# A change to a kernel

A Trainium2 kernel in raw Bass. Each change is traced through the code before it is run; then its result is given, and at the end why.

## The inputs

The reference program's inputs, by name, type and shape:

~~~text
L0_attn_x: float32 [4, 1024, 256]
L0_attn_Wq: float32 [256, 1024]
L0_attn_Wk: float32 [256, 1024]
L0_attn_Wv: float32 [256, 1024]
L0_attn_W_pre_th: float32 [16, 16]
L0_attn_W_post_th: float32 [16, 16]
L0_attn_mem_k: float32 [16, 4, 64]
L0_attn_mem_v: float32 [16, 4, 64]
L0_attn_head_scale_params: float32 [1, 16, 1, 1]
L0_attn_Wg: float32 [256, 1024]
L0_attn_bg: float32 [1024]
L0_attn_Wo: float32 [1024, 256]
L0_ffn_W_fc: float32 [1024, 256]
L0_ffn_ln_w: float32 [1024]
L0_ffn_ln_b: float32 [1024]
L0_ffn_W_proj: float32 [256, 1024]
~~~

## The kernel

This version passes the check below. Parts that the changes do not touch are left out, as marked.

~~~python
import math
import numpy as np
import concourse.bass as bass
import concourse.mybir as mybir
from contextlib import ExitStack
B, N, DIM = 4, 1024, 256
H, DH = 16, 64
MEM, TOPK = 4, 64
HID = 1024
P = 128
DC = DIM // P
FC = HID // P
HP = H // 2
INNER = H * DH
MACRO = 512
U = N // MACRO
TT = MACRO // P
IB = N // P
R8 = P // H
TPB = P // R8
TPH = TPB // 2
JW = MEM + N
FFN_W = DC * HID + FC * (DIM + 1) + 2 * DIM
LN_EPS = 1e-5
Q_EPS = 1e-6
L2_EPS = 1e-12
QK_SCALE = 10.0
NEG = float(np.finfo(np.float32).min)
MASKED = -2.0 ** 40
DRING = 2
RING = 6
FAST_IB = 1
DAMP = (0.95, 0.65)
SMALL = 2.0 ** -50
F32 = mybir.dt.float32
ALU = mybir.AluOpType
ACT = mybir.ActivationFunctionType
def width(ib):
    return MEM + P * (ib + 1)
def pieces(n):
    k = -(-n // 512)
    cuts = [n * i // k for i in range(k + 1)]
    return list(zip(cuts[:-1], cuts[1:]))
def semaphores(nc, ctx, prefix, names, keep=()):
    made = {name: [ctx.enter_context(nc.semaphore(f"{prefix}_{name}{i}")) for i in range(count)]
            for name, count in names.items()}
    rounds = [sem for name, sems in made.items() if name not in keep for sem in sems]
    ends = {name: ctx.enter_context(nc.semaphore(f"{prefix}_{name}")) for name in ("arrive", "go", "passed")}
    return {"rounds": rounds, **ends, **{name: sems if len(sems) > 1 else sems[0] for name, sems in made.items()}}
def end_round(s, eng, b, leader=False):
    eng.drain().then_inc(s["arrive"], 1)
    if leader:
        eng.wait_ge(s["arrive"], 5 * (b + 1))
        eng.sem_inc(s["passed"], 1)
        for sem in s["rounds"]:
            eng.sem_clear(sem)
        eng.sem_inc(s["go"], 1)
    eng.wait_ge(s["go"], b + 1)
    eng.sem_inc(s["passed"], 1)
def ffn_buffers(nc, ctx, tag):
    def sb(name, shape):
        return ctx.enter_context(nc.sbuf_tensor(f"{tag}_{name}", shape, F32))
    b = {}
    b["x"] = sb("x", [P, 2, TT, DIM])
    b["xn"] = sb("xn", [P, TT, DIM])
    b["xnT"] = sb("xnT", [P, DC, MACRO])
    b["gT"] = sb("gT", [P, FC, MACRO])
    b["g2T"] = sb("g2T", [P, FC, MACRO])
    b["bn"] = sb("bn", [P, TT, 6])
    b["mv"] = sb("mv", [P, TT, 2])
    b["std"] = sb("std", [P, TT])
    b["rstd"] = sb("rstd", [P, TT])
    b["st"] = sb("st", [P, TT, 2])
    b["nv"] = sb("nv", [P, TT])
    b["nmu"] = sb("nmu", [P, TT])
    b["hstd"] = sb("hstd", [P, TT])
    b["hrstd"] = sb("hrstd", [P, TT])
    b["t1"] = sb("t1", [P, TT, DIM])
    b["t2"] = sb("t2", [P, TT, DIM])
    return b
FFN_SEMS = dict(gsum=1, x_in=2, stat=1, std=1, xn=1, tr=1, xnT=1, hid=1, gelu=1, sq=1, g_used=1,
                out=1, hstat=1, hstd=1, res=1, stored=2, link=1)
QKV_SEMS = dict(proj=1, square=1, ssq=1, norm=1, qk=1, qk_st=2, gate=1, sig=1, gs=1, g_st=2, val=1, v_out=1,
                v_st=2)
def build(nc, x, Wq, Wk, Wv, pre_th, post_th, mem_kT, mem_v, hs_col, Wg, bg_col, Wo, WfcT, lnw_col, lnb_col, WpT,
          ident_c, blocks_c, delta_c, mask_c, guess_c, out):
    def dram(name, shape):
        return nc.dram_tensor(name, shape, F32, kind="Internal").ap()
# ... lines 89 to 96 left out
    with ExitStack() as top:
        def sb(name, shape):
            return top.enter_context(nc.sbuf_tensor(name, shape, F32))
        ps = [top.enter_context(nc.psum_tensor(f"bank{i}", [P, 512], F32)) for i in range(8)]
# ... lines 101 to 104 left out
        with ExitStack() as ctx:
            ffn_w = ctx.enter_context(nc.sbuf_tensor("ffn_w1", [P, FFN_W], F32))
            blocks = ctx.enter_context(nc.sbuf_tensor("blocks", [P, P], F32))
            weights_setup(nc, ps, ident, blocks, ones, ffn_w, wd, eps, ident_c, blocks_c, WfcT, WpT, lnw_col, lnb_col)
            token_stage(nc, (ps, ident, ones, ffn_w, eps), "a", x, x1d,
                        qkv=(blocks, Wq, Wk, Wv, Wg, bg_col, hs_col, mem_kT, mkT, qd, kd, vd, gd))
        attention(nc, ps, mkT, ones, qd, kd, gd, vd, x1d, x2d, sd, pre_th, post_th, mem_v, Wo, delta_c, mask_c,
                  guess_c)
        with ExitStack() as ctx:
            ffn_w = ctx.enter_context(nc.sbuf_tensor("ffn_w2", [P, FFN_W], F32))
            token_stage(nc, (ps, ident, ones, ffn_w, eps), "c", x2d, out, wd=wd)
def ffn_views(ffn_w):
    a = DC * HID
    b = a + FC * (DIM + 1)
    return (ffn_w[:, 0:a].rearrange("p (c f) -> p c f", c=DC), ffn_w[:, a:b].rearrange("p (c f) -> p c f", c=FC),
            ffn_w[:, b:b + DIM], ffn_w[:, b + DIM:b + 2 * DIM])
def weights_setup(nc, ps, ident, blocks, ones, ffn_w, wd, eps, ident_c, blocks_c, WfcT, WpT, lnw_col, lnb_col):
    Wfc, Wp, Bsum, Csum = ffn_views(ffn_w)
    with ExitStack() as ctx:
        def sb(name, shape):
            return ctx.enter_context(nc.sbuf_tensor(name, shape, F32))
        raw = sb("w_raw", [P, 2, HID * DC])
        absw = sb("w_abs", [P, 2, HID * DC])
        asum = sb("w_asum", [P, 2])
        thr = sb("w_thr", [P, 2])
        nthr = sb("w_nthr", [P, 2])
        neg = sb("w_neg", [P, 2, HID * DC])
        tern = sb("w_tern", [P, HID * DC])
        wb = sb("w_b", [P, FC, DIM])
        lnw = sb("lnw", [P, FC])
# ... lines 135 to 138 left out
        def _(sp):
            sp.dma_start(raw[:, 0, :].rearrange("p (c f) -> p c f", c=DC),
                         WfcT.rearrange("(c p) f -> p c f", p=P)).then_inc(s["load"], 16)
            sp.dma_start(raw[:, 1, :].rearrange("p (c f) -> p c f", c=FC),
                         WpT.rearrange("(c p) f -> p c f", p=P)).then_inc(s["load"], 16)
            sp.dma_start(lnw[:], lnw_col).then_inc(s["load"], 16)
            sp.dma_start(lnb[:], lnb_col).then_inc(s["load"], 16)
            sp.dma_start(ident[:], ident_c).then_inc(s["load"], 16)
            sp.dma_start(blocks[:], blocks_c).then_inc(s["load"], 16)
            sp.wait_ge(s["done"], 2)
            sp.dma_start(wd, ffn_w[:]).then_inc(s["kept"], 16)
            sp.wait_ge(s["kept"], 16)
        @block.scalar
        def _(act):
            act.wait_ge(s["load"], 96)
            for i in range(2):
                nc.scalar.activation(absw[:, i, :], raw[:, i, :], ACT.Abs,
                                     accum_out=asum[:, i:i + 1]).then_inc(s["asum"], 1)
        @block.tensor
        def _(pe):
            pe.wait_ge(s["ones"], 1)
            pe.wait_ge(s["asum"], 2)
            nc.tensor.matmul(ps[0][:, 0:2], ones[:], asum[:], start=True, stop=True).then_inc(s["tot"], 1)
            pe.wait_ge(s["wp"], 2)
            for c in range(FC):
                nc.tensor.matmul(ps[1][:, 0:DIM], ones[:], Wp[:, c, 0:DIM], start=(c == 0), stop=(c == FC - 1))
            for c in range(FC):
                last = nc.tensor.matmul(ps[2][:, 0:DIM], ones[:], wb[:, c, :], start=(c == 0), stop=(c == FC - 1))
            last.then_inc(s["sums"], 1)
        @block.vector
        def _(dve):
            count = [0]
            def link(ins):
                count[0] += 1
                ins.then_inc(s["link"], 1)
                dve.wait_ge(s["link"], count[0])
# ... lines 175 to 182 left out
            for i in range(2):
                link(nc.vector.tensor_scalar(neg[:, i, :], raw[:, i, :], nthr[:, i:i + 1], None, ALU.is_lt))
            nc.vector.scalar_tensor_tensor(out=ffn_w[:, 0:DC * HID], in0=raw[:, 0, :],
                                           scalar=thr[:, 0:1], in1=neg[:, 0, :], op0=ALU.is_gt, op1=ALU.subtract)
            link(nc.vector.scalar_tensor_tensor(out=tern[:], in0=raw[:, 1, :], scalar=thr[:, 1:2], in1=neg[:, 1, :],
# ... lines 188 to 196 left out
def token_stage(nc, consts, tag, src, dst, qkv=None, wd=None):
    ps, ident, ones, ffn_w, eps = consts
    Wfc, Wp, Bsum, Csum = ffn_views(ffn_w)
    with ExitStack() as ctx:
        def sb(name, shape):
            return ctx.enter_context(nc.sbuf_tensor(name, shape, F32))
        f = ffn_buffers(nc, ctx, tag)
        X, xn, xnT, gT, g2T = f["x"], f["xn"], f["xnT"], f["gT"], f["g2T"]
        LNS = 2 if qkv else 1
        names = dict(FFN_SEMS, ffn_w=1)
        if qkv:
            names.update(QKV_SEMS)
            names.update(dict(w_in=1, memk=1, mem=1))
        s = semaphores(nc, ctx, tag, names, keep=("w_in", "memk", "mem", "ffn_w"))
        if qkv:
            blocks, Wq_d, Wk_d, Wv_d, Wg_d, bg_col, hs_col, mem_kT, mkT, qd, kd, vd, gd = qkv
            W4 = sb("W4", [P, 4, DC, INNER])
            bg = sb("bg", [P, HP])
            hs = sb("hs", [P, HP])
# ... lines 216 to 219 left out
            rt = sb("rt", [P, 2, MACRO])
            rr = sb("rr", [P, 2, MACRO])
            ri = sb("ri", [P, 2, MACRO])
            qn = sb("qn", [P, 2, MACRO])
            sg = sb("sg", [P, 2, MACRO])
            gs = sb("gs", [P, 2, MACRO])
            vo = sb("vo", [P, 2, MACRO])
        QC = 2 * HP
        VC = TT * (INNER // 512)
        QB = (0, 1, 4, 5)
        block = ctx.enter_context(nc.Block())
        @block.sync
        def _(sp):
            if not qkv:
                sp.dma_start(ffn_w[:], wd).then_inc(s["ffn_w"], 16)
            if qkv:
                for i, w in enumerate((Wq_d, Wk_d, Wv_d, Wg_d)):
                    sp.dma_start(W4[:, i, :, :], w.rearrange("(c p) n -> p c n", p=P)).then_inc(s["w_in"], 16)
                sp.dma_start(bg[:], bg_col).then_inc(s["w_in"], 16)
                sp.dma_start(hs[:], hs_col).then_inc(s["w_in"], 16)
                sp.dma_start(mraw[:], mem_kT).then_inc(s["w_in"], 16)
            with sp.Fori(0, B) as b:
                for u in range(U):
                    if u == 0:
                        for v in range(U):
                            sp.dma_start(X[:, v], src[b, v * MACRO:(v + 1) * MACRO].rearrange(
                                "(t p) d -> p t d", p=P)).then_inc(s["x_in"][v], 16)
                    sp.wait_ge(s["res"], (u + 1) * TT)
                    sp.dma_start(dst[b, u * MACRO:(u + 1) * MACRO].rearrange("(t p) d -> p t d", p=P),
                                 X[:, u]).then_inc(s["stored"][u], 16)
                    if qkv:
                        tok = slice(u * MACRO, (u + 1) * MACRO)
                        for c in range(QC):
                            sp.wait_ge(s["qk"], u * QC + c + 1)
                            sp.dma_start((qd if c < HP else kd)[b, :, c % HP, tok],
                                         qn[:, c % 2, :]).then_inc(s["qk_st"][c % 2], 16)
                            if c % 2 == 1:
                                v = c // 2
                                sp.wait_ge(s["v_out"], u * VC + v + 1)
                                t, h = v // 2, v % 2
                                sp.dma_start(vd[b, u * MACRO + t * P:u * MACRO + (t + 1) * P,
                                                h * 512:(h + 1) * 512],
                                             vo[:, v % 2, :]).then_inc(s["v_st"][v % 2], 16)
                        for c in range(HP):
                            sp.wait_ge(s["gs"], u * HP + c + 1)
                            sp.dma_start(gd[b, :, c, tok], gs[:, c % 2, :]).then_inc(s["g_st"][c % 2], 16)
                for v in range(U):
                    sp.wait_ge(s["stored"][v], 16)
                if qkv:
                    for v in range(2):
                        sp.wait_ge(s["qk_st"][v], 16 * U * QC // 2)
                        sp.wait_ge(s["g_st"][v], 16 * U * HP // 2)
                        sp.wait_ge(s["v_st"][v], 16 * U * VC // 2)
                end_round(s, sp, b, leader=True)
        @block.tensor
        def _(pe):
            if not qkv:
                pe.wait_ge(s["ffn_w"], 16)
            if qkv:
                pe.wait_ge(s["w_in"], 112)
                pe.wait_ge(s["memk"], 1)
                nc.tensor.matmul(ps[3][:, 0:HP * MEM], blocks[:], msq[:], start=True, stop=True).then_inc(s["memk"], 1)
            with pe.Fori(0, B) as b:
                for u in range(U):
                    n = u
                    def turn(k):
                        pe.wait_ge(s["xn"], (n * LNS + k + 1) * TT)
                        for c in range(DC):
                            for t in range(TT):
                                last = nc.tensor.transpose(ps[c][:, t * P:(t + 1) * P],
                                                           xn[:, t, c * P:(c + 1) * P], ident[:])
                        last.then_inc(s["tr"], 1)
                        pe.wait_ge(s["xnT"], (n * LNS + k + 1) * DC)
                    turn(0)
                    for h in range(FC):
                        if h >= 2:
                            pe.wait_ge(s["gelu"], n * FC + h - 1)
                        for c in range(DC):
                            last = nc.tensor.matmul(ps[2 + h % 2][:], Wfc[:, c, h * P:(h + 1) * P], xnT[:, c, :],
                                                    start=(c == 0), stop=(c == DC - 1))
                        last.then_inc(s["hid"], 1)
                    pe.wait_ge(s["gelu"], (n + 1) * FC)
                    for t in range(TT):
                        for h in range(FC):
                            nc.tensor.matmul(ps[4 + t][:, 0:DIM + 1], gT[:, h, t * P:(t + 1) * P], Wp[:, h, :],
                                             start=(h == 0), stop=(h == FC - 1))
                        if t == 0:
                            pe.wait_ge(s["gsum"], n + 1)
                        nc.tensor.matmul(ps[4 + t][:, DIM + 1:DIM + 2], g2T[:, 0, t * P:(t + 1) * P], ones[:, 0:1],
                                         start=True, stop=True).then_inc(s["out"], 1)
                    if not qkv:
                        continue
                    turn(1)
                    for c in range(QC + 1):
                        if c < QC:
                            if c >= 4:
                                pe.wait_ge(s["qk"], n * QC + c - 3)
                            for k in range(DC):
                                last = nc.tensor.matmul(ps[QB[c % 4]][:],
                                                        W4[:, c // HP, k, (c % HP) * P:(c % HP + 1) * P],
                                                        xnT[:, k, :], start=(k == 0), stop=(k == DC - 1))
                            last.then_inc(s["proj"], 1)
                        if c >= 1:
                            pe.wait_ge(s["square"], n * QC + c)
                            if c >= 3:
                                pe.wait_ge(s["norm"], n * QC + c - 2)
                            nc.tensor.matmul(ps[2 + (c - 1) % 2][:], blocks[:], sq[:, (c - 1) % 2, :], start=True,
                                             stop=True).then_inc(s["ssq"], 1)
                        if c < QC and c % 2 == 1:
                            v = c // 2
                            t, h = v // 2, v % 2
                            if v >= 2:
                                pe.wait_ge(s["v_out"], n * VC + v - 1)
                            for k in range(DC):
                                last = nc.tensor.matmul(ps[6 + v % 2][:], xnT[:, k, t * P:(t + 1) * P],
                                                        W4[:, 2, k, h * 512:(h + 1) * 512], start=(k == 0),
                                                        stop=(k == DC - 1))
                            last.then_inc(s["val"], 1)
                    for c in range(HP):
                        if c < 2:
                            pe.wait_ge(s["v_out"], (n + 1) * VC)
                        else:
                            pe.wait_ge(s["sig"], n * HP + c - 1)
                        for k in range(DC):
                            last = nc.tensor.matmul(ps[6 + c % 2][:], W4[:, 3, k, c * P:(c + 1) * P], xnT[:, k, :],
                                                    start=(k == 0), stop=(k == DC - 1))
                        last.then_inc(s["gate"], 1)
                    pe.wait_ge(s["qk"], (n + 1) * QC)
                end_round(s, pe, b)
        @block.scalar
        def _(act):
            if qkv:
                act.wait_ge(s["w_in"], 112)
                nc.scalar.activation(msq[:], mraw[:], ACT.Square).then_inc(s["memk"], 1)
                act.wait_ge(s["memk"], 2)
                nc.scalar.activation(mrt[:], ps[3][:, 0:HP * MEM], ACT.Sqrt).then_inc(s["memk"], 1)
            with act.Fori(0, B) as b:
                for u in range(U):
                    n = u
                    def norm(k):
                        act.wait_ge(s["stat"], (n * LNS + k + 1))
                        nc.scalar.activation(f["std"][:], f["mv"][:, :, 1], ACT.Sqrt,
                                             bias=eps[:, 0:1]).then_inc(s["std"], 1)
                        act.wait_ge(s["tr"], n * LNS + k + 1)
                        for c in range(DC):
                            nc.scalar.activation(xnT[:, c, :], ps[c][:], ACT.Copy).then_inc(s["xnT"], 1)
                    norm(0)
                    for h in range(FC):
                        act.wait_ge(s["hid"], n * FC + h + 1)
                        nc.scalar.activation(gT[:, h, :], ps[2 + h % 2][:], ACT.Gelu).then_inc(s["gelu"], 1)
                    act.wait_ge(s["hstat"], n + 1)
                    nc.scalar.activation(f["hstd"][:], f["nv"][:], ACT.Sqrt, bias=eps[:, 0:1],
                                         scale=-1.0).then_inc(s["hstd"], 1)
                    if not qkv:
                        continue
                    norm(1)
                    for c in range(QC + 1):
                        if c < QC:
                            act.wait_ge(s["proj"], n * QC + c + 1)
                            if c >= 2:
                                act.wait_ge(s["ssq"], n * QC + c - 1)
                            nc.scalar.activation(sq[:, c % 2, :], ps[QB[c % 4]][:], ACT.Square).then_inc(s["square"], 1)
                        if c >= 1:
                            act.wait_ge(s["ssq"], n * QC + c)
                            if c >= 3:
                                act.wait_ge(s["qk"], n * QC + c - 2)
                            nc.scalar.activation(rt[:, (c - 1) % 2, :], ps[2 + (c - 1) % 2][:],
                                                 ACT.Sqrt).then_inc(s["norm"], 1)
                        if c < QC and c % 2 == 1:
                            v = c // 2
                            act.wait_ge(s["val"], n * VC + v + 1)
                            if v >= 2:
                                act.wait_ge(s["v_st"][v % 2], 16 * (n * (VC // 2) + v // 2))
                            nc.scalar.activation(vo[:, v % 2, :], ps[6 + v % 2][:], ACT.Copy).then_inc(s["v_out"], 1)
                    act.wait_ge(s["v_st"][0], 16 * (n + 1) * (VC // 2))
                    act.wait_ge(s["v_st"][1], 16 * (n + 1) * (VC // 2))
                    for c in range(HP):
                        act.wait_ge(s["gate"], n * HP + c + 1)
                        if c >= 2:
                            act.wait_ge(s["gs"], n * HP + c - 1)
                        nc.scalar.activation(sg[:, c % 2, :], ps[6 + c % 2][:], ACT.Sigmoid,
                                             bias=bg[:, c:c + 1]).then_inc(s["sig"], 1)
                end_round(s, act, b)
        @block.gpsimd
        def _(pool):
            with pool.Fori(0, B) as b:
                for u in range(U):
                    n = u
                    for h in range(FC):
                        pool.wait_ge(s["gelu"], n * FC + h + 1)
                        nc.gpsimd.tensor_tensor(g2T[:, h, :], gT[:, h, :], gT[:, h, :], ALU.mult).then_inc(s["sq"], 1)
                    if not qkv:
                        continue
                    for c in range(HP):
                        pool.wait_ge(s["sig"], n * HP + c + 1)
                        if c >= 2:
                            pool.wait_ge(s["g_st"][c % 2], 16 * (n * (HP // 2) + c // 2))
                        nc.gpsimd.tensor_scalar(gs[:, c % 2, :], sg[:, c % 2, :], hs[:, c:c + 1], None,
                                                ALU.mult).then_inc(s["gs"], 1)
                    pool.wait_ge(s["g_st"][0], 16 * (n + 1) * (HP // 2))
                    pool.wait_ge(s["g_st"][1], 16 * (n + 1) * (HP // 2))
                end_round(s, pool, b)
        @block.vector
        def _(dve):
            count = [0]
            def link(ins):
                count[0] += 1
                ins.then_inc(s["link"], 1)
                dve.wait_ge(s["link"], count[0])
            if not qkv:
                dve.wait_ge(s["ffn_w"], 16)
            if qkv:
                dve.wait_ge(s["memk"], 3)
                nc.vector.tensor_scalar(mrt[:], mrt[:], L2_EPS, None, ALU.max).then_inc(s["mem"], 1)
                dve.wait_ge(s["mem"], 1)
                nc.vector.reciprocal(msq[:], mrt[:]).then_inc(s["mem"], 1)
                dve.wait_ge(s["mem"], 2)
                nc.vector.tensor_tensor(mkT[:], mraw[:], msq[:], ALU.mult)
            with dve.Fori(0, B) as b:
                for u in range(U):
                    n = u
                    def norm(k):
                        for t in range(TT):
                            link(nc.vector.bn_stats(f["bn"][:, t, :], X[:, u, t, :]))
                            link(nc.vector.bn_aggr(f["mv"][:, t, :], f["bn"][:, t, :]))
                        dve.sem_inc(s["stat"], 1)
                        dve.wait_ge(s["std"], n * LNS + k + 1)
                        link(nc.vector.reciprocal(f["rstd"][:], f["std"][:]))
                        for t in range(TT):
                            nc.vector.tensor_scalar(xn[:, t, :], X[:, u, t, :], f["mv"][:, t, 0:1],
                                                    f["rstd"][:, t:t + 1], ALU.subtract, ALU.mult).then_inc(s["xn"], 1)
                    dve.wait_ge(s["x_in"][u], 16)
                    norm(0)
                    for h in range(1, FC):
                        dve.wait_ge(s["sq"], n * FC + h + 1)
                        last = nc.vector.tensor_tensor(g2T[:, 0, :], g2T[:, 0, :], g2T[:, h, :], ALU.add)
                        if h < FC - 1:
                            link(last)
                    last.then_inc(s["gsum"], 1)
                    for t in range(TT):
                        dve.wait_ge(s["out"], n * TT + t + 1)
                        link(nc.vector.tensor_scalar(f["st"][:, t, :], ps[4 + t][:, DIM:DIM + 2], 1.0 / HID, None,
                                                     ALU.mult))
                    link(nc.vector.tensor_scalar(f["nmu"][:], f["st"][:, :, 0], -1.0, None, ALU.mult))
                    link(nc.vector.tensor_tensor(f["nv"][:], f["st"][:, :, 0], f["st"][:, :, 0], ALU.mult))
                    nc.vector.tensor_tensor(f["nv"][:], f["nv"][:], f["st"][:, :, 1],
                                            ALU.subtract).then_inc(s["hstat"], 1)
                    dve.wait_ge(s["hstd"], n + 1)
                    link(nc.vector.reciprocal(f["hrstd"][:], f["hstd"][:]))
                    for t in range(TT):
                        link(nc.vector.scalar_tensor_tensor(out=f["t1"][:, t], in0=Bsum, scalar=f["nmu"][:, t:t + 1],
                                                            in1=ps[4 + t][:, 0:DIM], op0=ALU.mult, op1=ALU.add))
                        link(nc.vector.scalar_tensor_tensor(out=f["t2"][:, t], in0=f["t1"][:, t],
                                                            scalar=f["hrstd"][:, t:t + 1], in1=Csum,
                                                            op0=ALU.mult, op1=ALU.add))
                        nc.vector.scalar_tensor_tensor(out=X[:, u, t], in0=f["t2"][:, t], scalar=0.5,
                                                       in1=X[:, u, t], op0=ALU.mult, op1=ALU.add).then_inc(s["res"], 1)
                    dve.wait_ge(s["res"], (n + 1) * TT)
                    if qkv:
                        norm(1)
                        for c in range(QC):
                            dve.wait_ge(s["norm"], n * QC + c + 1)
                            link(nc.vector.tensor_scalar(rr[:, c % 2, :], rt[:, c % 2, :], L2_EPS, None, ALU.max))
                            link(nc.vector.reciprocal(ri[:, c % 2, :], rr[:, c % 2, :]))
                            if c >= 2:
                                dve.wait_ge(s["qk_st"][c % 2], 16 * (n * (QC // 2) + c // 2))
                            nc.vector.scalar_tensor_tensor(out=qn[:, c % 2, :], in0=ps[QB[c % 4]][:],
                                                           scalar=QK_SCALE if c < HP else 1.0, in1=ri[:, c % 2, :],
                                                           op0=ALU.mult, op1=ALU.mult).then_inc(s["qk"], 1)
                        dve.wait_ge(s["qk_st"][0], 16 * (n + 1) * (QC // 2))
                        dve.wait_ge(s["qk_st"][1], 16 * (n + 1) * (QC // 2))
                end_round(s, dve, b)
def attention(nc, ps, mkT, ones, qd, kd, gd, vd, x1d, x2d, sd, pre_th, post_th, mem_v, Wo_d, delta_c, mask_c,
              guess_c):
    S = IB * TPB
    MPC = [len(pieces(width(s // TPB))) for s in range(S)]
    MCUM = [sum(MPC[:s]) for s in range(S + 1)]
    HPC = [len(pieces(width(k // H))) for k in range(IB * H)]
    HCUM = [sum(HPC[:k]) for k in range(IB * H + 1)]
    HSTEPS = 12
    HEADS = [range(H * t // HSTEPS, H * (t + 1) // HSTEPS) if t < HSTEPS else range(0) for t in range(TPB)]
    PG = [-(-(s // TPB + 1) // 4) + 1 for s in range(S)]
    PCUM = [sum(PG[:s]) for s in range(S + 1)]
    SNR = 2
    G0 = 4
    def score_slot(k):
        if k < H:
            return k // G0 % SNR, k % G0 * width(0), k // G0 // SNR
        return k % SNR, 0, H // G0 // SNR + (k - H) // SNR
    FAST = FAST_IB * TPB
    SHARE = IB // 2 * TPB
    SQ = [(i - FAST + 1 if i >= FAST and k == 0 else 0) for i in range(S) for k in range(MPC[i])]
    TWO = IB // 2 - 1
    ATO = [(TWO + 1) * (hb % 2) if hb // 2 < TWO else 0 for hb in range(2 * IB)]
    with ExitStack() as ctx:
        def sb(name, shape, dt=F32):
            return ctx.enter_context(nc.sbuf_tensor(name, shape, dt))
        kT = sb("kT", [P, HP, JW])
        V = sb("V", [P, IB, INNER])
        vm = sb("vm", [MEM, INNER])
        qT = sb("qT", [P, 2, HP, P])
        gT = sb("gateT", [P, HP, P])
        Sn = sb("Sn", [P, SNR, JW])
        Sg = sb("Sg", [P, DRING, JW])
        D = sb("D", [P, RING, JW])
        SG = sb("SG", [P, 2, JW])
        W = sb("W", [P, 2, JW])
        junk = sb("junk", [P, JW], mybir.dt.bfloat16)
        E = sb("E", [P, 2, JW])
        AT = sb("AT", [P, IB + 1, H, P // 2])
        UT = sb("UT", [P, HP, P])
        Wo = sb("Wo", [P, HP, DIM])
# ... lines 532 to 559 left out
        s = semaphores(nc, ctx, "t", dict(c_in=1, kpre=1, konst=1, k_in=IB, v_in=IB, q_in=2, g_in=1, mem_k=1, s_ps=1, s_sb=1,
                                    s_st=SNR, sg_in=DRING, mixed=1, d_raw=1, d_ok=1, rmax=1, nm=1, exp=1, sums=1, nt0=1, nt1=1, nt2=1,
                                    cnt1=1, cnt2=1, cnt3=1, prep=1, side=1, v=1, pick=1, vk=1, bad=1, any=1, flag=1, prob=1,
                                    link=1, general=1, chain=1,
                                    rinv=1, kr=1, post=1, at=1, av=1, ut=1, y=1, x_in=2, x_ok=1,
                                    x_st=2), keep=("c_in", "kpre", "konst", "general"))
        block = ctx.enter_context(nc.Block())
        @block.sync
        def _(sp):
# ... lines 569 to 577 left out
            with sp.Fori(0, B) as b:
                def keys(ib):
                    r = slice(ib * P, (ib + 1) * P)
                    sp.dma_start(kT[:, :, MEM + ib * P:MEM + (ib + 1) * P], kd[b, :, :, r]).then_inc(s["k_in"][ib], 16)
                    if ib >= 2:
                        sp.wait_ge(s["s_ps"], HCUM[H * (ib - 1)])
                    sp.dma_start(qT[:, ib % 2], qd[b, :, :, r]).then_inc(s["q_in"][ib % 2], 16)
                def late(ib):
                    r = slice(ib * P, (ib + 1) * P)
                    sp.dma_start(V[:, ib, :], vd[b, r, :]).then_inc(s["v_in"][ib], 16)
                    if ib >= 1:
                        sp.wait_ge(s["ut"], 2 * ib)
                    sp.dma_start(gT[:], gd[b, :, :, r]).then_inc(s["g_in"], 16)
                    if ib >= 2:
                        sp.wait_ge(s["x_ok"], ib - 1)
                    sp.dma_start(x1[:, ib % 2], x1d[b, r, :]).then_inc(s["x_in"][ib % 2], 16)
                def store(ib, h):
                    k = ib * H + h
                    n = width(ib)
                    if ib == 0:
                        sp.wait_ge(s["s_sb"], HCUM[k + G0])
                        slot = score_slot(k)[0]
                        sp.dma_start(sd[0, h:h + G0, :, 0:n].rearrange("h r n -> r h n"),
                                     Sn[:, slot, 0:G0 * n].rearrange("p (h n) -> p h n", h=G0)).then_inc(
                                         s["s_st"][slot], 16)
                        return
                    sp.wait_ge(s["s_sb"], HCUM[k + 1])
                    sp.dma_start(sd[ib % 2, h, :, 0:n], Sn[:, k % SNR, 0:n]).then_inc(s["s_st"][k % SNR], 16)
                def load(i):
                    ib, t = i // TPB, i % TPB
                    n = width(ib)
                    if t == 0:
                        for v in range(SNR):
                            sp.wait_ge(s["s_st"][v], 16 * (H // G0 // SNR + H * ib // SNR))
                    if i >= DRING:
                        sp.wait_ge(s["mixed"], MCUM[i - DRING + 1])
                    sp.dma_start(Sg[:, i % DRING, 0:n],
                                 sd[ib % 2, :, t * R8:(t + 1) * R8, 0:n]).then_inc(s["sg_in"][i % DRING], 16)
# ... lines 616 to 622 left out
                for i in range(S):
# ... lines 624 to 627 left out
                    if i + DRING < S:
                        load(i + DRING)
                    if t == 10 and ib >= 1:
                        sp.wait_ge(s["x_ok"], ib)
                        sp.dma_start(x2d[b, (ib - 1) * P:ib * P, :],
                                     x2[:, (ib - 1) % 2]).then_inc(s["x_st"][(ib - 1) % 2], 16)
                    if t == 8 and ib + 2 < IB:
                        keys(ib + 2)
                    if t == 8 and ib >= 1:
                        late(ib)
                sp.wait_ge(s["x_ok"], IB)
# ... lines 639 to 644 left out
        def _(pe):
            pe.wait_ge(s["c_in"], 16 * (5 + 2 * H))
            pe.wait_ge(s["kpre"], 2)
            with pe.Fori(0, B) as b:
# ... lines 649 to 662 left out
                def mix(i, rest):
                    if not rest:
                        pe.wait_ge(s["sg_in"][i % DRING], 16 * (i // DRING + 1))
                    for k, (c0, c1) in enumerate(pieces(width(i // TPB))):
# ... lines 667 to 669 left out
                        if m >= 2:
                            pe.wait_ge(s["d_raw"], m - 1)
                        if m >= 2 and SQ[m - 2] > 0:
                            pe.wait_ge(s["sums"], SQ[m - 2])
                        nc.tensor.matmul(ps[2 + m % 2][:, 0:c1 - c0], kpre[:].rearrange("p h r -> p (h r)"),
                                         Sg[:, i % DRING, c0:c1], start=True, stop=True).then_inc(s["mixed"], 1)
                def post(i):
# ... lines 677 to 679 left out
                    for g in range(PG[i]):
                        m = PCUM[i] + g
                        free = bank_free(i, g)
                        if free > 0:
                            pe.wait_ge(s["at"], free)
                        bank = ps[7 if g == 0 else 4 + g % 2]
                        if g == 0:
                            last = nc.tensor.matmul(bank[0:MEM, 0:P], E[:, i % 2, 0:MEM], kr[:, i % 2, :],
                                                    start=True, stop=True)
                        else:
                            for c in range(4 * (g - 1), min(4 * g, ib + 1)):
                                last = nc.tensor.matmul(bank[:, (c % 4) * P:(c % 4 + 1) * P],
# ... lines 692 to 694 left out
                def bank_free(i, g):
                    for j in range(i, -1, -1):
                        for f in reversed(range(PG[j])):
                            if (j < i or f < g) and (f == g == 0 or (f * g > 0 and f % 2 == g % 2)):
                                return PCUM[j] + f + 1
                    return 0
                def any_bad(i):
                    n = i - FAST
                    pe.wait_ge(s["bad"], n + 1)
                    if n >= 1:
                        pe.wait_ge(s["flag"], n)
                    nc.tensor.matmul(ps[7][64:65, 0:1], bad[:, i % RING, 0:1], ones[:, 0:1], start=True,
                                     stop=True).then_inc(s["any"], 1)
                def values(hb, part):
                    ib = hb // 2
                    if part == 0:
# ... lines 711 to 713 left out
                        if hb >= 1:
                            pe.wait_ge(s["ut"], hb)
                        if hb % 2 == 0 and hb >= 2:
                            pe.wait_ge(s["x_ok"], ib)
                    for h in range(part * H // 2, (part + 1) * H // 2):
# ... lines 719 to 727 left out
                def project(ib):
                    pe.wait_ge(s["ut"], 2 * (ib + 1))
                    for p in range(HP):
                        last = nc.tensor.matmul(ps[6][:, 0:DIM], UT[:, p, :], Wo[:, p, :], start=(p == 0),
                                                stop=(p == HP - 1))
                    last.then_inc(s["y"], 1)
# ... lines 734 to 736 left out
                for k in range(S + 9):
                    ib, t = k // TPB, k % TPB
                    heads = HEADS[t] if ib + 1 < IB else range(0)
                    if k < S:
                        mix(k, True)
# ... lines 742 to 747 left out
                    if FAST + 4 <= k < S + 4:
                        any_bad(k - 4)
                    if k >= 14 and (k - 14) % TPH == 0:
                        values((k - 14) // TPH, 1)
                    if 5 <= k < S + 5:
                        post(k - 5)
                    if k >= 13 and (k - 13) % TPH == 0:
                        values((k - 13) // TPH, 0)
                    if k >= 24 and (k - 24) % TPB == 0:
                        project((k - 24) // TPB)
                end_round(s, pe, b)
        @block.scalar
        def _(act):
            with act.Fori(0, B) as b:
                def mixed(i):
                    if i >= RING:
                        act.wait_ge(s["prob"], i - RING + 1)
                    for k, (c0, c1) in enumerate(pieces(width(i // TPB))):
                        m = MCUM[i] + k
                        act.wait_ge(s["mixed"], m + 1)
                        src, dst = ps[2 + m % 2][:, 0:c1 - c0], D[:, i % RING, c0:c1]
                        if i >= FAST and k == 0:
                            nc.scalar.activation(dst, src, ACT.Identity,
                                                 accum_out=sums[:, i % RING, 0:1]).then_inc(s["d_raw"], 1)
# ... lines 772 to 777 left out
                            nc.scalar.activation(junk[:, 0:c1 - c0], src, ACT.Square, scale=1.0 / math.sqrt(c1 - c0),
                                                 accum_out=sums[:, i % RING, 1:2]).then_inc(s["sums"], 1)
                        else:
                            nc.scalar.activation(dst, src, ACT.Copy).then_inc(s["d_raw"], 1)
                def count(i, r):
# ... lines 783 to 787 left out
                    if r == 1:
                        act.wait_ge(s["cnt1"], min(o + 2, S - FAST))
                    if r == 2 and o >= 2:
                        act.wait_ge(s["pick"], o - 1)
                    out = SG[:, i % 2, 0:n] if r == 2 else junk[:, 0:n]
                    nc.scalar.activation(out, D[:, i % RING, 0:n], ACT.Sign, bias=nt[:, i % RING, r:r + 1],
                                         accum_out=cnt[:, i % RING, r:r + 1]).then_inc(s[f"cnt{r + 1}"], 1)
                def exps(i):
                    n = width(i // TPB)
                    act.wait_ge(s["nm"], i + 1)
                    if i >= 2:
                        act.wait_ge(s["post"], PCUM[i - 1])
                    nc.scalar.activation(E[:, i % 2, 0:n], D[:, i % RING, 0:n], ACT.Exp,
                                         bias=nmax[:, i % RING:i % RING + 1]).then_inc(s["exp"], 1)
                def turned(i):
                    ib, t, hb = i // TPB, i % TPH, i // TPH
                    need = hb - 1 if ib < TWO else hb
                    if t == 0 and need >= 1:
                        act.wait_ge(s["av"], need)
                    for g in range(PG[i]):
                        m = PCUM[i] + g
                        act.wait_ge(s["post"], m + 1)
                        bank = ps[7 if g == 0 else 4 + g % 2]
                        if g == 0:
                            dst = AT[0:MEM, ATO[hb] + ib + 1, :, t * R8:(t + 1) * R8]
                            src = bank[0:MEM, 0:P].rearrange("p (h r) -> p h r", h=H)
                        else:
                            c0, c1 = 4 * (g - 1), min(4 * g, ib + 1)
                            dst = AT[:, c0 + ATO[hb]:c1 + ATO[hb], :, t * R8:(t + 1) * R8]
                            src = bank[:, 0:(c1 - c0) * P].rearrange("p (c h r) -> p c h r", h=H, r=R8)
                        nc.scalar.activation(dst, src, ACT.Copy).then_inc(s["at"], 1)
                for k in range(S + 6):
                    if FAST + 3 <= k < S + 3:
                        count(k - 3, 2)
                    if k < S:
                        mixed(k)
                    if k >= 6 and (k - 6) % TPH > 0:
                        turned(k - 6)
                    if FAST + 1 <= k < S + 1:
# ... lines 827 to 829 left out
                    if 4 <= k < S + 4:
                        exps(k - 4)
                    if k >= 6 and (k - 6) % TPH == 0:
                        turned(k - 6)
                end_round(s, act, b)
# ... lines 835 to 848 left out
                def chain(ins):
                    links[0] += 1
                    ins.then_inc(s["chain"], 1)
                    pool.wait_ge(s["chain"], links[0])
                ts, tt = nc.gpsimd.tensor_scalar, nc.gpsimd.tensor_tensor
                def causal(i):
                    ib, t = i // TPB, i % TPB
                    n = width(ib)
                    pool.wait_ge(s["d_raw"], MCUM[i + 1])
                    d = D[:, i % RING, n - P:n]
                    tt(d, d, mask[:, P - R8 - R8 * t:2 * P - R8 - R8 * t], ALU.add).then_inc(s["d_ok"], 1)
                def first_guess(i):
                    e, n = i % RING, pieces(width(i // TPB))[0][1]
                    pool.wait_ge(s["sums"], i - FAST + 1)
                    if i > FAST:
                        pool.wait_ge(s["nt0"], i - FAST)
                    chain(ts(mom[:, 0:1], sums[:, e, 0:1], -1.0 / n, None, ALU.mult))
                    chain(ts(mom[:, 3:4], mom[:, 0:1], mom[:, 0:1], sums[:, e, 1:2], ALU.mult,
                             ALU.subtract))
                    chain(ts(mom[:, 5:6], mom[:, 3:4], -1.0, 0.0, ALU.mult, ALU.max))
                    chain(tt(dev[:, e:e + 1], mom[:, 5:6], half[:], ALU.pow))
                    ts(nt[:, e, 0:1], dev[:, e:e + 1], guess[:, 0, i:i + 1], mom[:, 0:1], ALU.mult,
                       ALU.add).then_inc(s["nt0"], 1)
                def better(i, r):
                    e, n = i % RING, width(i // TPB)
                    pool.wait_ge(s[f"cnt{r}"], i - FAST + 1)
                    if i > FAST:
                        pool.wait_ge(s[f"nt{r}"], i - FAST)
                    chain(ts(upd[:, r - 1:r], cnt[:, e, r - 1:r], float(n - 2 * TOPK + 1), dev[:, e:e + 1], ALU.add,
                             ALU.mult))
                    ts(nt[:, e, r:r + 1], upd[:, r - 1:r], guess[:, r, i:i + 1], nt[:, e, r - 1:r], ALU.mult,
                       ALU.add).then_inc(s[f"nt{r}"], 1)
# ... lines 881 to 894 left out
                def judge(i):
                    e, o = i % RING, i - FAST
                    pool.wait_ge(s["pick"], o + 1)
                    chain(ts(bad[:, e, 2:3], m8[:, e, 0:1], w[:, e, 1:2], 1.0 / SMALL, ALU.mult, ALU.mult))
                    chain(ts(bad[:, e, 1:2], bad[:, e, 2:3], nt[:, e, 2:3], 0.0, ALU.add, ALU.is_equal))
                    ts(bad[:, e, 0:1], w[:, e, 2:3], -15.5, bad[:, e, 1:2], ALU.is_lt,
                       ALU.add).then_inc(s["bad"], 1)
                def spread(i):
                    pool.wait_ge(s["rinv"], i + 1)
                    if i >= 2:
                        pool.wait_ge(s["post"], PCUM[i - 1])
                    ts(kr[:, i % 2, :], kpost[:].rearrange("p h r -> p (h r)"), ri[:, i % 2:i % 2 + 1], 1.0,
                       ALU.mult, ALU.mult).then_inc(s["kr"], 1)
# ... lines 908 to 924 left out
        def _(dve):
            dve.wait_ge(s["konst"], 1)
            with dve.Fori(0, B) as b:
                links = [0]
                def link(ins):
                    links[0] += 1
                    ins.then_inc(s["link"], 1)
                    dve.wait_ge(s["link"], links[0])
                def scores(ib, h):
                    k = ib * H + h
                    slot, o, before = score_slot(k)
                    if before > 0:
                        dve.wait_ge(s["s_st"][slot], 16 * before)
                    for i, (c0, c1) in enumerate(pieces(width(ib))):
                        m = HCUM[k] + i
                        dve.wait_ge(s["s_ps"], m + 1)
                        nc.vector.tensor_copy(Sn[:, slot, o + c0:o + c1], ps[m % 2][:, 0:c1 - c0]).then_inc(s["s_sb"], 1)
                def row_max(i):
                    dve.wait_ge(s["d_ok"], i + 1)
                    nc.vector.tensor_reduce(rmax[:, i % RING:i % RING + 1], D[:, i % RING, 0:width(i // TPB)],
                                            mybir.AxisListType.X, ALU.max).then_inc(s["rmax"], 1)
                    dve.wait_ge(s["rmax"], i + 1)
                    nc.vector.tensor_scalar(nmax[:, i % RING:i % RING + 1], rmax[:, i % RING:i % RING + 1], -1.0,
                                            None, ALU.mult).then_inc(s["nm"], 1)
                def search(i):
                    e, h, n, o = i % RING, i % 2, width(i // TPB), i - FAST
                    dve.wait_ge(s["side"], o + 1)
                    if i >= SHARE:
                        dve.wait_ge(s["v"], i - SHARE + 1)
                    else:
                        link(nc.vector.tensor_scalar(W[:, h, 0:n], D[:, e, 0:n], w[:, e, 1:2], SMALL, ALU.mult,
                                                     ALU.mult))
# ... lines 957 to 967 left out
                def general(i):
# ... lines 969 to 972 left out
                    def step(ins):
                        count[0] += 1
                        ins.then_inc(s["general"], 1)
                        dve.wait_ge(s["general"], count[0])
                    for r in range(TOPK // 8):
                        t8 = top8[:, 8 * r:8 * r + 8]
                        step(nc.vector.max(t8, d if r == 0 else rest))
                        if r < TOPK // 8 - 1:
                            step(nc.vector.match_replace(out=rest, in_to_replace=t8, in_values=d if r == 0 else rest,
                                                         imm_value=NEG))
                    step(nc.vector.tensor_copy(vk[:, e:e + 1], top8[:, TOPK - 1:TOPK]))
                def threshold(i):
                    if MEM + (i + 1) * R8 <= TOPK:
                        link(nc.vector.memset(vk[:, i % RING:i % RING + 1], 2 * MASKED))
                        return
                    if i < FAST:
                        general(i)
                        return
                    dve.wait_ge(s["any"], i - FAST + 1)
                    nc.vector.tensor_copy(flag[0:1, i % 2:i % 2 + 1], ps[7][64:65, 0:1]).then_inc(s["flag"], 1)
# ... lines 993 to 997 left out
                def select(i):
                    e, n = i % 2, width(i // TPB)
                    dve.wait_ge(s["exp"], i + 1)
                    if i >= 2:
                        dve.wait_ge(s["kr"], i - 1)
                    nc.vector.scalar_tensor_tensor(out=E[:, e, 0:n], in0=D[:, i % RING, 0:n], scalar=vk[:, i % RING:i % RING + 1],
                                                   in1=E[:, e, 0:n], op0=ALU.is_ge, op1=ALU.mult,
                                                   accum_out=rs[:, e:e + 1]).then_inc(s["prob"], 1)
                    dve.wait_ge(s["prob"], i + 1)
                    nc.vector.reciprocal(ri[:, e:e + 1], rs[:, e:e + 1]).then_inc(s["rinv"], 1)
                def gated(hb):
                    ib = hb // 2
                    dve.wait_ge(s["av"], hb + 1)
                    if hb % 2 == 0:
                        dve.wait_ge(s["g_in"], 16 * (ib + 1))
                        if ib >= 1:
                            dve.wait_ge(s["y"], ib)
                    o = (hb % 2) * (P // 2)
                    nc.vector.tensor_tensor(UT[:, :, o:o + P // 2], ps[6][:].rearrange("p (c r) -> p c r", c=HP),
                                            gT[:, :, o:o + P // 2], ALU.mult).then_inc(s["ut"], 1)
                def residual(ib):
                    dve.wait_ge(s["y"], ib + 1)
                    dve.wait_ge(s["x_in"][ib % 2], 16 * (ib // 2 + 1))
                    if ib >= 2:
                        dve.wait_ge(s["x_st"][ib % 2], 16 * (ib // 2))
                    nc.vector.tensor_tensor(x2[:, ib % 2, :], ps[6][:, 0:DIM], x1[:, ib % 2, :],
                                            ALU.add).then_inc(s["x_ok"], 1)
                for h in range(H):
                    scores(0, h)
                for k in range(S + 9):
                    ib, t = k // TPB, k % TPB
                    heads = HEADS[t] if ib + 1 < IB else range(0)
                    if 5 <= k < S + 5:
                        threshold(k - 5)
# ... lines 1032 to 1038 left out
                    if FAST + 3 <= k < S + 3:
                        search(k - 3)
                    if k >= 14 and (k - 14) % TPH == 0:
                        gated((k - 14) // TPH)
                    if k >= 24 and (k - 24) % TPB == 0:
                        residual((k - 24) // TPB)
                end_round(s, dve, b)
def guess_table():
    table = np.zeros((P, 3, IB * TPB), np.float32)
    for tile in range(FAST_IB * TPB, IB * TPB):
        for r in range(R8):
            keys = MEM + tile * R8 + r + 1
            lo, hi = -8.0, 8.0
            while hi - lo > 1e-9:
                mid = (lo + hi) / 2
                if 0.5 * math.erfc(mid / math.sqrt(2)) * keys > TOPK - 0.5:
                    lo = mid
                else:
                    hi = mid
            density = math.exp(-lo * lo / 2) / math.sqrt(2 * math.pi)
            table[r::R8, 0, tile] = -lo
            for k, damp in enumerate(DAMP):
                table[r::R8, 1 + k, tile] = -0.5 * damp / (keys * density)
    return table
def kernel(L0_attn_x, L0_attn_Wq, L0_attn_Wk, L0_attn_Wv, L0_attn_W_pre_th, L0_attn_W_post_th, L0_attn_mem_k,
           L0_attn_mem_v, L0_attn_head_scale_params, L0_attn_Wg, L0_attn_bg, L0_attn_Wo, L0_ffn_W_fc, L0_ffn_ln_w,
# ... lines 1065 to 1090 left out
    for name, a in layout.items():
        a = np.ascontiguousarray(a)
        arrays[f"in_{name}"] = a
        args.append(nc.dram_tensor(f"in_{name}", a.shape, mybir.dt.from_np(a.dtype), kind="ExternalInput").ap())
    out = nc.dram_tensor("out_x", (B, N, DIM), F32, kind="ExternalOutput").ap()
    build(nc, *args, out)
    r = run_bass_kernel_spmd(nc, [arrays], core_ids=[0])
    return r.results[0]["out_x"]
~~~

## The check

Each version is built for the chip and then run in the instruction-level simulator with its race detector on. The run must end, and the outputs must be finite and agree with the reference within bounds. A version can fail by a data race, a semaphore race, a deadlock, NaN or inf, wrong values, a read of memory that it has not written, or a refusal by the build. The simulator fills memory that was never written with NaN and refuses most reads of bytes that still belong to an earlier tile.

## Change 1, to the kernel above

~~~diff
--- before.py
+++ after.py
@@ -289,8 +289,13 @@
                                 last = nc.tensor.transpose(ps[c][:, t * P:(t + 1) * P],
                                                            xn[:, t, c * P:(c + 1) * P], ident[:])
                         last.then_inc(s["tr"], 1)
+                        if not qkv and k == 1:
+                            return
                         pe.wait_ge(s["xnT"], (n * LNS + k + 1) * DC)
-                    turn(0)
+                    if qkv or u == 0:
+                        turn(0)
+                    else:
+                        pe.wait_ge(s["xnT"], (n + 1) * DC)
                     for h in range(FC):
                         if h >= 2:
                             pe.wait_ge(s["gelu"], n * FC + h - 1)
@@ -298,7 +303,11 @@
                             last = nc.tensor.matmul(ps[2 + h % 2][:], Wfc[:, c, h * P:(h + 1) * P], xnT[:, c, :],
                                                     start=(c == 0), stop=(c == DC - 1))
                         last.then_inc(s["hid"], 1)
+                    if not qkv and u + 1 < U:
+                        turn(1)
                     pe.wait_ge(s["gelu"], (n + 1) * FC)
+                    if n > 0:
+                        pe.wait_ge(s["res"], n * TT)
                     for t in range(TT):
                         for h in range(FC):
                             nc.tensor.matmul(ps[4 + t][:, 0:DIM + 1], gT[:, h, t * P:(t + 1) * P], Wp[:, h, :],
@@ -363,10 +372,13 @@
                         act.wait_ge(s["tr"], n * LNS + k + 1)
                         for c in range(DC):
                             nc.scalar.activation(xnT[:, c, :], ps[c][:], ACT.Copy).then_inc(s["xnT"], 1)
-                    norm(0)
+                    if qkv or u == 0:
+                        norm(0)
                     for h in range(FC):
                         act.wait_ge(s["hid"], n * FC + h + 1)
                         nc.scalar.activation(gT[:, h, :], ps[2 + h % 2][:], ACT.Gelu).then_inc(s["gelu"], 1)
+                    if not qkv and u + 1 < U:
+                        norm(1)
                     act.wait_ge(s["hstat"], n + 1)
                     nc.scalar.activation(f["hstd"][:], f["nv"][:], ACT.Sqrt, bias=eps[:, 0:1],
                                          scale=-1.0).then_inc(s["hstd"], 1)
@@ -439,23 +451,29 @@
                 for u in range(U):
                     n = u
                     def norm(k):
+                        v = u if qkv else u + k
                         for t in range(TT):
-                            link(nc.vector.bn_stats(f["bn"][:, t, :], X[:, u, t, :]))
+                            link(nc.vector.bn_stats(f["bn"][:, t, :], X[:, v, t, :]))
                             link(nc.vector.bn_aggr(f["mv"][:, t, :], f["bn"][:, t, :]))
                         dve.sem_inc(s["stat"], 1)
                         dve.wait_ge(s["std"], n * LNS + k + 1)
                         link(nc.vector.reciprocal(f["rstd"][:], f["std"][:]))
                         for t in range(TT):
-                            nc.vector.tensor_scalar(xn[:, t, :], X[:, u, t, :], f["mv"][:, t, 0:1],
+                            nc.vector.tensor_scalar(xn[:, t, :], X[:, v, t, :], f["mv"][:, t, 0:1],
                                                     f["rstd"][:, t:t + 1], ALU.subtract, ALU.mult).then_inc(s["xn"], 1)
-                    dve.wait_ge(s["x_in"][u], 16)
-                    norm(0)
+                    if qkv or u == 0:
+                        dve.wait_ge(s["x_in"][u], 16)
+                        norm(0)
                     for h in range(1, FC):
                         dve.wait_ge(s["sq"], n * FC + h + 1)
                         last = nc.vector.tensor_tensor(g2T[:, 0, :], g2T[:, 0, :], g2T[:, h, :], ALU.add)
                         if h < FC - 1:
                             link(last)
                     last.then_inc(s["gsum"], 1)
+                    if not qkv and u + 1 < U:
+                        dve.wait_ge(s["x_in"][u + 1], 16)
+                        dve.wait_ge(s["tr"], n + 1)
+                        norm(1)
                     for t in range(TT):
                         dve.wait_ge(s["out"], n * TT + t + 1)
                         link(nc.vector.tensor_scalar(f["st"][:, t, :], ps[4 + t][:, DIM:DIM + 2], 1.0 / HID, None,
~~~

### Trace

1. Hunks in order.
 - PE `turn`: returns after `tr` when `not qkv and k == 1`, skipping the `xnT` wait (banks ps[0], ps[1]).
 - PE: `turn(0)` runs only if `qkv or u == 0`; otherwise there is a bare wait `xnT >= (n + 1) * DC`.
 - PE: `turn(1)` after the hidden loop in stage "c"; new wait `res >= n * TT` when n > 0, in both stages, before ps[4..7] are written.
 - ACT: `norm(0)` only if `qkv or u == 0`; `norm(1)` after the Gelu loop in stage "c" (std, xnT).
 - DVE `norm`: block index v = u for qkv, u + k otherwise (X, bn, mv, rstd, xn).
 - DVE: `x_in` wait and `norm(0)` only if `qkv or u == 0`; after `gsum`, stage "c" waits `x_in[u + 1]` and `tr`, then runs `norm(1)`.

2. Stage "a" first. With qkv set, every guard `qkv or u == 0` is true, every `not qkv` block is absent, and v = u. The one addition is PE `res >= 4` at u=1. DVE finishes `res` 4 of u=0 before its own `norm(1)` and q/k loop, and PE's last wait of u=0 is `qk >= QC`, produced by that loop. The new wait is already met; stage "a" is unchanged.

3. Stage "c" has LNS = 1, DC = 2, TT = 4, FC = 8, U = 2. Counts by hand:
 - u=0, k=0: `xn >= 4`, `tr` to 1, `stat >= 1`, `std >= 1`, `xnT` to 2.
 - u=0, k=1: PE `xn >= (0 + 1 + 1) * 4 = 8`, `tr` to 2, ACT `stat >= 2` and `tr >= 2`, DVE `std >= 2`, `xnT` to 4.
 - u=1: PE `xnT >= (1 + 1) * 2 = 4`; no further norm on any engine, since `u + 1 < U` is false.
The totals agree per round: 8 xn, 2 tr, 2 std, 4 xnT. `count[0]` of `link` runs in emission order and still meets each linked instruction once, so its waits match.

4. Is there a cycle in u=0? PE waits in `turn(1)` for xn 8. DVE reaches `norm(1)` after `sq >= 8`, which needs Gelu 1 to 8 and so hid 1 to 8; PE issued all those before `turn(1)`. DVE's `tr >= 1` comes from `turn(0)`. DVE raises stat to 2 and waits std 2; ACT is in `norm(1)` just after its eighth Gelu and gives it. DVE then gives xn 8, PE gives tr 2, ACT copies xnT. PE goes to `gelu >= 8` (met) and `gsum >= 1`, which DVE raised before `norm(1)`. Then out 1 to 4, DVE `hstat`, ACT `hstd`, DVE res 1 to 4. Each wait has an earlier source.

5. Does u=1 run? PE: xnT is 4, hidden matmuls h=0 and 1 go without a Gelu wait, h=2 waits `gelu >= 9`. ACT must first pass `hstat >= 1`, which depends on out 4 from PE's u=0, already issued. Then Gelu 9 to 16. PE waits `gelu >= 16`, then `res >= 4`, which DVE supplies in u=0 without anything from PE's u=1. DVE meanwhile waits `sq >= 10` and on; Pool follows Gelu. gsum becomes 2, PE's t=0 wait is `gsum >= 2`. The chain ends.

6. ps[4..7]: formerly `turn(0)` of u=1 waited for xn produced after the residual, so PE could not reach these banks early. Now PE runs ahead while DVE reads `in1=ps[4 + t][:, 0:DIM]`. PE's next write there follows `pe.wait_ge(s["res"], n * TT)` with 4. Each res increment comes after the linked t1 that reads its bank, so all four reads are finished. That added wait replaces the lost order.

7. ps[0] and ps[1]: `turn(1)` rewrites them after PE's `xnT >= 2`, meaning both ACT copies completed. ACT's second copies wait `tr >= 2`, on the last transpose. The Trainium skill's tensor engine page says matmuls start and complete in program order, and a transpose is a matmul, so that increment covers all eight. No transpose follows in u=1, and the next round comes after `end_round`. ps[2] and ps[3] in u=1 follow PE's `gelu >= 8`. No bank has two engines at once.

8. xnT: ACT's second copy overwrites what the hidden matmuls of u=0 read. ACT has passed `hid >= 8` for its eighth Gelu, and `tr >= 2` comes later still on PE. The new values are read by PE only after xnT 4, which covers both column chunks. Closed by `act.wait_ge(s["hid"], n * FC + h + 1)` at h=7.

9. xn, mv, rstd: does DVE's second pass overwrite xn while PE transposes it? `dve.wait_ge(s["tr"], n + 1)` with 1 stands before `norm(1)`. The same wait orders DVE's own unlinked first-pass `tensor_scalar` reads of mv and rstd, because tr 1 follows xn 4. DVE order alone would not be a fence here. ACT's first read of mv ended before std 1, which DVE waited for. std is rewritten by ACT after stat 2, raised after the linked first reciprocal.

10. X: `norm(1)` at u=0 reads X[:, 1] after `x_in[1] >= 16`; SP issues both loads at u=0 before any `res` wait, each with its own semaphore. The residual of u=0 writes X[:, 0], a different half. At u=1 the in-place write to X[:, 1] follows out 5 to 8; those follow PE's `xn >= 8`, so the normalising reads are complete. The store of X[:, 1] waits res 8. X[:, 0] is not reloaded before `stored` and the round's end.

11. gT and g2T: Gelu 9 rewrites gT[:, 0]. ACT passed `hstat >= 1`, which lies after out 4 (PE's reads done) and after sq 8 (Pool's reads done). Pool rewrites g2T[:, 0] only after Gelu 9, so PE's read of it for u=0 is finished and DVE's sums are behind gsum. DVE's u=1 sum on g2T[:, 0] waits sq 10 as well. nothing left open there.

12. st, nv, nmu, t1, t2, hrstd: they are not touched by the DVE norm. `norm(1)` sits between gsum and the first st write and shares no buffer with them. ACT's `hstd` of u=1 follows hstat 2, behind the linked first `hrstd`. The trailing `res >= 4` wait on DVE holds t2 and X reads before u=1.

13. Semaphore ambiguity: could a wait meet a wrong increment? xn 5 to 8 need tr 1, which PE raises after its `xn >= 4`. tr 2 needs xn 8, after DVE's `tr >= 1`. xnT 3 needs tr 2, after PE's `xnT >= 2`. res 5 needs out 5, which PE raises after its `res >= 4`. Each semaphore has one incrementing engine. The skipped `xnT` wait is picked up in u=1 on PE, so no increment is outstanding at the clear; all engines drain before `arrive`.

14. Legality: no new tensor, dtype or engine; the indices v stay in 0 to 1, and `u + 1` is guarded by `u + 1 < U`. No space grows. Lines left out in `build` and elsewhere do not bear on stage "c" order.

15. Weighing: no fault found. The riskiest new accesses are the u=1 writes to ps[4..7] while DVE finishes u=0, closed by `pe.wait_ge(s["res"], n * TT)`, and the early xn rewrite, closed by `dve.wait_ge(s["tr"], n + 1)`. The forecast is that the version passes the check.

Verdict before the run: it passes the check (chance of passing: 94 in 100).

### Result

The version passed the check.

## Why change 1 passed

A near version failed with a data race:

~~~text
PsumBankConflict: PSUM bank conflict (core 0): PE WRITE(bank4) and the earlier DVE READ(bank4) both use PSUM bank 4, partitions 0-31, and nothing orders them: the earlier instruction is DVE instruction #7069 and engine PE is only synchronized with DVE instructions through #7067.
[cut]
~~~

From that version to this one:

~~~diff
--- before.py
+++ after.py
@@ -307,4 +307,6 @@
                         turn(1)
                     pe.wait_ge(s["gelu"], (n + 1) * FC)
+                    if n > 0:
+                        pe.wait_ge(s["res"], n * TT)
                     for t in range(TT):
                         for h in range(FC):
~~~

The place most easily broken is banks ps[4] to ps[7] in stage "c". Before the change, PE could not start u=1 until `xn` was produced, and DVE's `norm(0)` for u=1 came after the residual of u=0. The change moves that normalisation to `norm(1)`, right after `gsum`, so this order is lost: PE can run through the u=1 hidden matmuls and reach `nc.tensor.matmul(ps[4 + t][:, 0:DIM + 1], ...)` while DVE still reads `in1=ps[4 + t][:, 0:DIM]` for u=0.

The line that restores it is `pe.wait_ge(s["res"], n * TT)`, 4 at u=1. Each `res` increment follows the linked `t1` instruction that reads its bank, so 4 means all four reads are complete.

The near version differs only by lacking that wait. Its message names a PE write and an earlier DVE read of bank 4, with PE synchronized with DVE only through #7067 while the read is #7069. Likely this is the t=0 residual read of ps[4]; the message prints numbers, not source lines. The rule comes from the message and from the PSUM page: two engines on one bank and quadrant must be ordered by a semaphore, since the hardware does not arbitrate. On a chip: not run.

The trace in hindsight. The forecast was right. Step 6 decided it: it named the order that the moved normalisation loses and the `res` wait of 4 that replaces it. The near version confirms that step, since removing this one wait gives the bank 4 conflict. The counts recompute: xn 8, tr 2, std 2, xnT 4, res 8 per round in stage "c". The pass settles the deadlock doubt of steps 4 and 5 and the race doubts of steps 7 to 12 for the simulator. One sentence of step 13 is false as written: "Each semaphore has one incrementing engine" holds for the counts that the step lists, but `end_round` has all five engines raise `arrive` and `passed`, and in stage "a" both ACT and PE raise `memk`. Step 14 assumes, and cannot show, that the lines left out of `build` and elsewhere do not bear on the order in stage "c".

To carry over. When work for the next block is hoisted ahead of the current block's tail, list every buffer whose reuse was ordered only through the moved work, PSUM banks included, and find for each a wait on the last reader.
